# A change to a kernel

A Trainium2 kernel in raw Bass. Each change is traced through the code before it is run; then its result is given, and at the end why.

## The inputs

The reference program's inputs, by name, type and shape:

~~~text
x: float32 [32, 128, 128]
ctx_1024: float32 [32, 128, 128]
L0_xattn_Wq: float32 [128, 128]
L0_xattn_bq: float32 [128]
L0_xattn_Wk: float32 [128, 128]
L0_xattn_bk: float32 [128]
L0_xattn_Wv: float32 [128, 128]
L0_xattn_bv: float32 [128]
L0_xattn_Wo: float32 [128, 128]
L0_xattn_bo: float32 [128]
L0_ffn_gate_w: float32 [8, 128]
L0_ffn_gate_b: float32 [8]
L0_ffn_up_w: float32 [8, 408, 128]
L0_ffn_up_b: float32 [8, 408]
L0_ffn_gp_w: float32 [8, 408, 128]
L0_ffn_gp_b: float32 [8, 408]
L0_ffn_down_w: float32 [8, 128, 408]
L0_ffn_down_b: float32 [8, 128]
L1_xattn_Wq: float32 [128, 128]
L1_xattn_bq: float32 [128]
L1_xattn_Wk: float32 [128, 128]
L1_xattn_bk: float32 [128]
L1_xattn_Wv: float32 [128, 128]
L1_xattn_bv: float32 [128]
L1_xattn_Wo: float32 [128, 128]
L1_xattn_bo: float32 [128]
L1_ffn_wg: float32 [8, 128]
L1_ffn_w1: float32 [8, 256, 128]
L1_ffn_w3: float32 [8, 256, 128]
L1_ffn_w2: float32 [8, 128, 256]
~~~

## The kernel

This version passes the check below. Parts that the changes do not touch are left out, as marked.

~~~python
from contextlib import ExitStack
import concourse.bass as bass
from concourse import mybir
F32 = mybir.dt.float32
# ... lines 5 to 10 stand in the diff
HEADS = 16
HD = D // HEADS
QUADS = 4
GROUPS = HEADS // QUADS
SLOT = 32
ONES = 3 * HD
EXPERTS = 8
EPS = 1e-5
def need(engine, semaphore, count):
    if not isinstance(count, int) or count > 0:
        engine.wait_ge(semaphore, count)
# ... lines 22 to 45 stand in the diff
                        sp.dma_start(X[:], t["x"].rearrange("b p d -> p b d")).then_inc(loaded, 16)
                        sp.wait_ge(loaded, 16)
                    @block.gpsimd
                    def _(pool):
                        nc.gpsimd.memset(QB[:].bitcast(F32), 0.0)
# ... lines 51 to 59 stand in the diff
                half = inner.enter_context(nc.sbuf_tensor(f"half_{tag}", [P, 3, B], F32))
                stats_done = inner.enter_context(nc.semaphore(f"stats_done_{tag}"))
                aggr_done = inner.enter_context(nc.semaphore(f"aggr_done_{tag}"))
                eps_done = inner.enter_context(nc.semaphore(f"eps_done_{tag}"))
                with nc.Block() as block:
                    @block.vector
                    def _(dve):
                        with dve.Fori(0, B) as b:
                            nc.vector.bn_stats(stats[:, b, :], X[:, b, :]).then_inc(stats_done, 1)
                        dve.wait_ge(stats_done, B)
                        V = nc.vector
# ... lines 71 to 82 left out
                    def _(pool):
                        pool.wait_ge(aggr_done, 6)
                        nc.gpsimd.tensor_scalar(rstd[:], rstd[:], 1.0, EPS, ALU.mult,
                                                ALU.add).then_inc(eps_done, 1)
                        pool.wait_ge(eps_done, 1)
                        nc.gpsimd.tensor_tensor(rstd[:], rstd[:], minus_half[:], ALU.pow)
        def attention(layer):
            tag = f"L{layer}"
            scale = (1.0 / D ** 0.5) if layer == 0 else HD ** -0.5
            with ExitStack() as inner:
                def isb(name, shape, dtype=F32):
                    return inner.enter_context(nc.sbuf_tensor(f"{name}_{tag}", shape, dtype))
                def sem(name):
                    return inner.enter_context(nc.semaphore(f"{name}_{tag}"))
# ... lines 97 to 107 left out
                XN = isb("XN", [P, 2, D])
# ... lines 109 to 118 left out
                NM = isb("NM", [P, 2, GROUPS, P])
                MX = isb("MX", [P, 2, HEADS])
                E = isb("E", [P, GROUPS, QUADS, P])
                OS = isb("OS", [P, 2, GROUPS, P])
# ... lines 123 to 125 left out
                bank_t, bank_q, bank_k, bank_o = banks[0], banks[1], banks[2], banks[7]
                bank_s, bank_st = banks[3:5], banks[5:7]
                params_in = sem("params_in")
# ... lines 129 to 132 left out
                xn_ready, xb_ready = sem("xn_ready"), sem("xb_ready")
                t_done, xct_ready = sem("t_done"), sem("xct_ready")
# ... lines 135 to 142 left out
                out_done, x_done = sem("out_done"), sem("x_done")
                N_PARAMS = 10
                def pipeline(engine, step):
                    for n in range(-2, 4):
                        step(n, n % 4)
                    with engine.Fori(0, (B - 8) // 4) as j:
                        for r in range(4):
                            step(4 * j + 4 + r, r)
                    for n in range(B - 4, B + 3):
                        step(n, n % 4)
                def exists(n, ahead):
                    return not isinstance(n, int) or 0 <= n + ahead < B
# ... lines 155 to 158 left out
                with nc.Block() as block:
# ... lines 160 to 172 left out
                        def step(n, r):
                            p, q = r % 2, 1 - r % 2
                            if exists(n, 1):
                                sp.wait_ge(k_ready, n + 2)
                                spread(KB, KS[:, (r + 1) % 4, :, :], q, kb_in)
                            if exists(n, -1):
                                sp.wait_ge(qa_ready, n)
                                spread(QB, QA[:, q, :, :], q, qb_in)
                            if exists(n, 2) and exists(n, 4):
                                sp.wait_ge(t_done, n + 3)
                                sp.dma_start(C[:, p, :], t["ctx"][n + 4]).then_inc(ctx_in[p], 16)
# ... lines 184 to 305 left out
                    def _(act):
# ... lines 307 to 313 left out
                        def step(n, r):
                            p, q = r % 2, 1 - r % 2
                            if exists(n, 1):
                                for bank, Z, b, done, ready, used in ((bank_k, ZK, bk, k_done, zk_ready, k_ready),
# ... lines 318 to 320 left out
                                    for g in range(GROUPS):
                                        ins = nc.scalar.activation(Z[:, q, g, :], bank[:, P * g:P * g + P], ACT.Identity,
                                                                   bias=b[:, g:g + 1])
# ... lines 324 to 345 left out
                    def _(dve):
# ... lines 347 to 352 left out
                        def step(n, r):
# ... lines 354 to 396 left out
                            if mid:
# ... lines 398 to 401 left out
                                nc.vector.tensor_scalar(high.bitcast(F32R), maxima, -1.0, None, ALU.mult).then_inc(nh_ready, 1)
                                dve.wait_ge(nh_ready, n + 1)
                                nc.vector.scalar_tensor_tensor(NM[:, p, :, ONES + 1:P:SLOT].bitcast(F32R), maxima, -1.0,
                                                               high, ALU.mult, ALU.subtract).then_inc(nm_ready, 1)
                            if exists(n, -3):
                                dve.wait_ge(out_done, n - 2)
                                dve.wait_ge(xb_ready, n - 2)
                                nc.vector.tensor_tensor(X[:, n - 3, :], bank_t[:, 0:P], XB[:, q, :],
                                                        ALU.add).then_inc(x_done, 1)
                        pipeline(dve, step)
# ... lines 412 to 424 stand in the diff
                T2 = isb("T2", [P, B, EXPERTS])
                T3 = isb("T3", [P, B, EXPERTS])
                R1 = isb("R1", [P, B])
# ... lines 428 to 438 stand in the diff
                    with engine.Fori(0, (NCH - 2) // 2) as j:
                        for u in range(2):
                            chunk(2 * j + 2 + u, u)
                with nc.Block() as block:
                    @block.sync
# ... lines 444 to 453 stand in the diff
                        def chunk(c, u):
                            pe.wait_ge(xn_ready, 4 * c + 4)
                            need(pe, xt_ready, c - 1)
                            for k in range(4):
                                mm = nc.tensor.transpose(bank_t[u][:, P * k:P * k + P], XN[:, u, k, :], ident[:])
                            mm.then_inc(t_done, 1)
                        chunks(pe, chunk)
                        pe.wait_ge(xt_ready, NCH)
                        for b in range(B):
# ... lines 463 to 468 stand in the diff
                            act.wait_ge(t_done, c + 1)
                            nc.scalar.activation(XT[:, bass.ds(4 * c, 4), :], bank_t[u][:].rearrange("p (k c) -> p k c", k=4),
                                                 ACT.Copy).then_inc(xt_ready, 1)
# ... lines 472 to 497 stand in the diff
                            then(V.tensor_tensor(T1[:], logits, gate_b[:].unsqueeze(1).to_broadcast([P, B, EXPERTS]), ALU.add))
                        else:
                            then(V.tensor_copy(T1[:], logits))
                        then(V.tensor_reduce(R1[:], T1[:], AX_X, ALU.max))
                        V.tensor_tensor(LG[:], T1[:], wide(R1), ALU.subtract).then_inc(exp_in, 1)
# ... lines 503 to 510 left out
                        then(V.scalar_tensor_tensor(T2[:], T3[:], 1.0, T2[:], ALU.is_equal, ALU.mult))
                        then(V.scalar_tensor_tensor(PR[:], T2[:], -2.0, T1[:], ALU.mult, ALU.add))
                        then(V.tensor_reduce(V2[:], PR[:], AX_X, ALU.max))
                        then(V.tensor_tensor(LG[:], PR[:], wide(V2), ALU.is_equal))
# ... lines 515 to 668 stand in the diff
                with nc.Block() as block:
                    @block.sync
                    def _(sp):
                        sp.dma_start(t["out"].rearrange("b p d -> p b d"), X[:]).then_inc(stored, 16)
                        sp.wait_ge(stored, 16)
        load_constants()
        for layer in range(2):
            layer_norm_stats(f"A{layer}")
            attention(layer)
# ... lines 678 to 683 stand in the diff
    a = {k: np.asarray(v) for k, v in inputs.items()}
    out = {"x": a["x"], "ctx": a["ctx_1024"]}
    def heads_out(w):
        v = np.zeros((D, GROUPS, QUADS, SLOT), w.dtype)
        for part in range(3):
# ... lines 689 to 692 left out
        for part in range(3):
# ... lines 694 to 712 left out
    out["L0_gateT"] = a["L0_ffn_gate_w"].T
    out["L1_gateT"] = a["L1_ffn_wg"].T
    out["L0_gateB"] = np.broadcast_to(a["L0_ffn_gate_b"], (P, EXPERTS))
# ... lines 716 to 723 stand in the diff
            full[:F] = dT
# ... lines 725 to 732 stand in the diff
    import concourse.bacc as _bacc
    from concourse import mybir as _mybir
    from concourse.bass_utils import run_bass_kernel_spmd as _run
# ... lines 736 to 740 left out
    shape = inputs["x"].shape
# ... lines 742 to 745 left out
~~~

## The check

Each version is built for the chip and then run in the instruction-level simulator with its race detector on. The run must end, and the outputs must be finite and agree with the reference within bounds. A version can fail by a data race, a semaphore race, a deadlock, NaN or inf, wrong values, a read of memory that it has not written, or a refusal by the build. The simulator fills memory that was never written with NaN and refuses most reads of bytes that still belong to an earlier tile. The race detector takes semaphore waits and drains, with what follows from them, as order. Queue order serves between TensorE's matmuls and transposes, except in the row-tile case below; on another engine it does not order a compute instruction's write after an earlier compute instruction's read, whatever the distance. It also counts as data races, when nothing orders them, two engines on one PSUM bank and 32-partition quadrant, reads included; two matmuls from different row tiles of one tiling mode into one bank and quadrant; and two Pool instructions in which different Q7 cores both read or both write the same 16 partitions, the cores being counted from each operand's start partition. A wait on an engine's compute instruction covers its earlier compute instructions. Most reads of SBUF or PSUM bytes last written under another tensor's name are refused, padding included.

## Change 1, to the kernel above

~~~diff
--- before.py
+++ after.py
@@ -5,6 +5,8 @@
 F32R = mybir.dt.float32r
 ALU = mybir.AluOpType
 ACT = mybir.ActivationFunctionType
+BF16 = mybir.dt.bfloat16
+I32 = mybir.dt.int32
 AX_X = mybir.AxisListType.X
 P = 128
 D = 128
@@ -22,24 +24,36 @@
 def build_program(nc, t):
     B = t["x"].shape[0]
     NCH = B // 4
-    CH = 4 * P
+    TOKENS = B * P
+    SUBTILES = 2 * B + EXPERTS
+    TRASH = 2 * TOKENS
+    ROUND = float(2 ** 23)
     with ExitStack() as ctx:
         def sb(name, shape):
             return ctx.enter_context(nc.sbuf_tensor(name, shape, F32))
         banks = [ctx.enter_context(nc.psum_tensor(f"bank{i}", [P, 512], F32)) for i in range(8)]
         X = sb("X", [P, B, D])
-        XT = sb("XT", [D, B, P])
-        comb = sb("comb", [P, B, EXPERTS])
+        weight = sb("weight", [P, 2, B])
         ident = sb("ident", [P, P])
         mean = sb("mean", [P, B])
         rstd = sb("rstd", [P, B])
         minus_half = sb("minus_half", [P, B])
+        earlier = sb("earlier", [P, P])
+        ones = sb("ones", [P, P])
+        count = sb("count", [P, P])
+        count_p = sb("count_p", [P, 1])
+        index = ctx.enter_context(nc.sbuf_tensor("index", [P, 2, SUBTILES], I32))
+        expert_of = ctx.enter_context(nc.sbuf_tensor("expert_of", [P, SUBTILES], I32))
+        xn_rows = nc.dram_tensor("xn_rows", [TOKENS, D], F32, kind="Internal").ap()
+        results = nc.dram_tensor("results", [TRASH + SUBTILES * P, D], F32, kind="Internal").ap()
         QB = ctx.enter_context(nc.sbuf_tensor("QB", [P, 2, GROUPS, QUADS, P], F32R))
         KB = ctx.enter_context(nc.sbuf_tensor("KB", [P, 2, GROUPS, QUADS, P], F32R))
         def load_constants():
             with ExitStack() as sems:
                 loaded = sems.enter_context(nc.semaphore("loaded_const"))
                 zeroed = sems.enter_context(nc.semaphore("ident_zeroed"))
+                count_i = sems.enter_context(nc.sbuf_tensor("count_i", [P, P], I32))
+                count_pi = sems.enter_context(nc.sbuf_tensor("count_pi", [P, 1], I32))
                 with nc.Block() as block:
                     @block.sync
                     def _(sp):
@@ -51,9 +65,16 @@
                         nc.gpsimd.memset(KB[:].bitcast(F32), 0.0)
                         nc.gpsimd.memset(minus_half[:], -0.5)
                         nc.gpsimd.memset(ident[:], 0.0).then_inc(zeroed, 1)
-                        pool.wait_ge(zeroed, 1)
+                        nc.gpsimd.memset(ones[:], 1.0).then_inc(zeroed, 1)
+                        nc.gpsimd.iota(count_i[:], [[1, P]], base=0, channel_multiplier=0).then_inc(zeroed, 1)
+                        nc.gpsimd.iota(count_pi[:], [[1, 1]], base=1, channel_multiplier=1).then_inc(zeroed, 1)
+                        pool.wait_ge(zeroed, 4)
                         nc.gpsimd.affine_select(out=ident[:], in_=ident[:], compare_op=ALU.not_equal, fill=1.0,
                                                 base=0, pattern=[[-1, P]], channel_multiplier=1)
+                        nc.gpsimd.affine_select(out=earlier[:], in_=ones[:], compare_op=ALU.is_gt, fill=0.0,
+                                                base=0, pattern=[[1, P]], channel_multiplier=-1)
+                        nc.gpsimd.tensor_copy(count[:], count_i[:])
+                        nc.gpsimd.tensor_copy(count_p[:], count_pi[:])
         def layer_norm_stats(tag):
             with ExitStack() as inner:
                 stats = inner.enter_context(nc.sbuf_tensor(f"stats_{tag}", [P, B, 6], F32))
@@ -412,13 +433,14 @@
         def route(layer):
             tag = f"R{layer}"
             with ExitStack() as inner:
-                def isb(name, shape):
-                    return inner.enter_context(nc.sbuf_tensor(f"{name}_{tag}", shape, F32))
+                def isb(name, shape, dtype=F32):
+                    return inner.enter_context(nc.sbuf_tensor(f"{name}_{tag}", shape, dtype))
                 def sem(name):
                     return inner.enter_context(nc.semaphore(f"{name}_{tag}"))
                 gate = isb("gate", [D, EXPERTS])
                 gate_b = isb("gate_b", [P, EXPERTS])
                 XN = isb("XN", [P, 2, 4, D])
+                XT = isb("XT", [D, B, P])
                 LG = isb("LG", [P, B, EXPERTS])
                 PR = isb("PR", [P, B, EXPERTS])
                 T1 = isb("T1", [P, B, EXPERTS])
@@ -428,11 +450,33 @@
                 V1 = isb("V1", [P, B])
                 V2 = isb("V2", [P, B])
                 KEEP = isb("KEEP", [P, B, EXPERTS])
-                bank_t, bank_l = banks[0:2], banks[2]
+                KEEPB = isb("KEEPB", [P, EXPERTS, B])
+                TOT = isb("TOT", [P, EXPERTS, B])
+                BEFORE = isb("BEFORE", [P, EXPERTS, B])
+                OVER = isb("OVER", [P, EXPERTS, B])
+                EDGE = isb("EDGE", [P, B])
+                tiles_of = isb("tiles_of", [P, EXPERTS])
+                tiles_to = isb("tiles_to", [P, EXPERTS])
+                SLOT_OF = isb("SLOT_OF", [P, 2 * B])
+                HI = isb("HI", [P, 2 * B])
+                LO = isb("LO", [P, 2 * B])
+                AT_LO = isb("AT_LO", [P, 2 * B, P], BF16)
+                AT_HI = isb("AT_HI", [P, 2 * B, SUBTILES], BF16)
+                WHO = isb("WHO", [P, 2 * B, 2, SUBTILES], BF16)
+                IDS = isb("IDS", [P, 2, SUBTILES])
+                UNUSED = isb("UNUSED", [P, SUBTILES])
+                ROW = isb("ROW", [P, 2, SUBTILES])
+                PASTEND = isb("PASTEND", [P, SUBTILES])
+                PAST = isb("PAST", [P, SUBTILES, EXPERTS - 1])
+                bank_t, bank_l, bank_r, bank_n, bank_i = banks[0:2], banks[2], banks[3], banks[4], banks[5]
                 params_in = sem("params_in")
                 xn_ready, t_done, xt_ready = sem("xn_ready"), sem("t_done"), sem("xt_ready")
                 lg_done, chain, exp_in, exp_out = sem("lg_done"), sem("chain"), sem("exp_in"), sem("exp_out")
-                keep_ready = sem("keep_ready")
+                keep_ready, picked, counted, placed = sem("keep_ready"), sem("picked"), sem("counted"), sem("placed")
+                rows_out = [sem("rows_out0"), sem("rows_out1")]
+                past_part = sem("past_part")
+                lo_ready, hi_ready, who_ready, ids_done = (sem("lo_ready"), sem("hi_ready"),
+                                                                     sem("who_ready"), sem("ids_done"))
                 def chunks(engine, chunk):
                     for c in range(2):
                         chunk(c, c)
@@ -444,10 +488,27 @@
                     def _(sp):
                         sp.dma_start(gate[:], t[f"L{layer}_gateT"]).then_inc(params_in, 16)
                         sp.dma_start(gate_b[:], t["L0_gateB"]).then_inc(params_in, 16)
+                        rows = xn_rows.rearrange("(b p) d -> p b d", p=P)
+                        def chunk(c, u):
+                            sp.wait_ge(xn_ready, 4 * c + 4)
+                            sp.dma_start(rows[:, bass.ds(4 * c, 4), :], XN[:, u, :, :]).then_inc(rows_out[u], 16)
+                        chunks(sp, chunk)
+                        for u in range(2):
+                            sp.wait_ge(rows_out[u], 16 * NCH // 2)
                     @block.gpsimd
                     def _(pool):
                         nc.gpsimd.memset(KEEP[:, :, 1:EXPERTS], 1.0)
                         nc.gpsimd.memset(KEEP[:, :, 0:1], 0.0).then_inc(keep_ready, 1)
+                        nc.gpsimd.memset(KEEPB[:, :, 1:B], 1.0)
+                        nc.gpsimd.memset(KEEPB[:, :, 0:1], 0.0)
+                        nc.gpsimd.tensor_scalar(PASTEND[:], count[:, 0:SUBTILES], float(P), float(TRASH), ALU.mult,
+                                                ALU.add).then_inc(past_part, 1)
+                        pool.wait_ge(past_part, 1)
+                        nc.gpsimd.tensor_tensor(PASTEND[:], PASTEND[:], count_p[:].to_broadcast([P, SUBTILES]), ALU.add)
+                        nc.gpsimd.tensor_scalar(EDGE[:], count[:, 0:B], float(P), None, ALU.mult).then_inc(keep_ready, 1)
+                        pool.wait_ge(hi_ready, 1)
+                        nc.gpsimd.tensor_tensor(WHO[:, :, 1, :], AT_HI[:],
+                                                count[:, 0:2 * B].unsqueeze(2).to_broadcast([P, 2 * B, SUBTILES]), ALU.mult).then_inc(who_ready, 1)
                     @block.tensor
                     def _(pe):
                         pe.wait_ge(params_in, 32)
@@ -463,6 +524,16 @@
                             mm = nc.tensor.matmul(bank_l[:, EXPERTS * b:EXPERTS * b + EXPERTS], XT[:, b, :], gate[:],
                                                   start=True, stop=True)
                         mm.then_inc(lg_done, 1)
+                        pe.wait_ge(picked, 1)
+                        chosen = T2[:].rearrange("p b e -> p (b e)")
+                        nc.tensor.matmul(bank_r[:, 0:B * EXPERTS], earlier[:], chosen, start=True, stop=True)
+                        nc.tensor.matmul(bank_n[:, 0:B * EXPERTS], ones[:], chosen, start=True, stop=True).then_inc(counted, 1)
+                        pe.wait_ge(lo_ready, 2)
+                        pe.wait_ge(who_ready, 2)
+                        for k in range(2 * B):
+                            mm = nc.tensor.matmul(bank_i[:, 0:2 * SUBTILES], AT_LO[:, k, :], WHO[:, k, :, :],
+                                                  start=(k == 0), stop=(k == 2 * B - 1))
+                        mm.then_inc(ids_done, 1)
                     @block.scalar
                     def _(act):
                         def chunk(c, u):
@@ -472,26 +543,30 @@
                         chunks(act, chunk)
                         act.wait_ge(exp_in, 1)
                         nc.scalar.activation(PR[:], LG[:], ACT.Exp).then_inc(exp_out, 1)
+                        act.wait_ge(hi_ready, 1)
+                        nc.scalar.activation(WHO[:, :, 0, :], AT_HI[:], ACT.Copy, scale=count_p[:]).then_inc(who_ready, 1)
                     @block.vector
                     def _(dve):
                         def chunk(c, u):
                             need(dve, t_done, c - 1)
+                            if not isinstance(c, int) or c >= 2:
+                                dve.wait_ge(rows_out[u], (c - u) * 8)
                             for k in range(4):
                                 nc.vector.tensor_scalar(XN[:, u, k, :], X[:, 4 * c + k, :],
                                                         mean[:, bass.ds(4 * c + k, 1)],
                                                         rstd[:, bass.ds(4 * c + k, 1)], ALU.subtract,
                                                         ALU.mult).then_inc(xn_ready, 1)
                         chunks(dve, chunk)
-                        count = [0]
+                        chained = [0]
                         def then(ins):
-                            count[0] += 1
+                            chained[0] += 1
                             ins.then_inc(chain, 1)
-                            dve.wait_ge(chain, count[0])
+                            dve.wait_ge(chain, chained[0])
                         V = nc.vector
                         def wide(a):
                             return a[:].unsqueeze(2).to_broadcast([P, B, EXPERTS])
                         dve.wait_ge(params_in, 32)
-                        dve.wait_ge(keep_ready, 1)
+                        dve.wait_ge(keep_ready, 2)
                         dve.wait_ge(lg_done, 1)
                         logits = bank_l[:, 0:B * EXPERTS].rearrange("p (b e) -> p b e", e=EXPERTS)
                         if layer == 0:
@@ -515,154 +590,260 @@
                         then(V.tensor_tensor_scan(T3[:].rearrange("p b e -> p (b e)"), KEEP[:].rearrange("p b e -> p (b e)"),
                                                   LG[:].rearrange("p b e -> p (b e)"), 0.0, ALU.mult, ALU.add))
                         then(V.scalar_tensor_tensor(LG[:], T3[:], 1.0, LG[:], ALU.is_equal, ALU.mult))
-                        then(V.tensor_tensor(T2[:], T2[:], LG[:], ALU.add))
-                        then(V.tensor_tensor(V1[:], V1[:], V2[:], ALU.add))
+                        then(V.tensor_copy(PR[:], T2[:]))
+                        V.tensor_tensor(T2[:], T2[:], LG[:], ALU.add).then_inc(picked, 1)
+                        then(V.tensor_tensor(R1[:], V1[:], V2[:], ALU.add))
                         if layer == 0:
-                            then(V.tensor_scalar(V1[:], V1[:], 1e-20, None, ALU.add))
-                        then(V.reciprocal(V2[:], V1[:]))
-                        then(V.tensor_tensor(T1[:], T1[:], T2[:], ALU.mult))
-                        then(V.tensor_tensor(comb[:], T1[:], wide(V2), ALU.mult))
+                            then(V.tensor_scalar(R1[:], R1[:], 1e-20, None, ALU.add))
+                        then(V.reciprocal(R1[:], R1[:]))
+                        then(V.tensor_tensor(weight[:, 0, :], V1[:], R1[:], ALU.mult))
+                        then(V.tensor_tensor(weight[:, 1, :], V2[:], R1[:], ALU.mult))
+                        def flat(a):
+                            return a[:].rearrange("p e b -> p (e b)")
+                        def by_expert(bank):
+                            return bank[:, 0:B * EXPERTS].rearrange("p (b e) -> p e b", e=EXPERTS)
+                        def over_batches(a):
+                            return a[:].unsqueeze(2).to_broadcast([P, EXPERTS, B])
+                        dve.wait_ge(counted, 1)
+                        then(V.tensor_copy(TOT[:], by_expert(bank_n)))
+                        then(V.tensor_tensor_scan(flat(BEFORE), flat(KEEPB), flat(TOT), 0.0, ALU.mult, ALU.add))
+                        then(V.tensor_tensor(OVER[:], BEFORE[:, :, B - 1:B].to_broadcast([P, EXPERTS, B]),
+                                             EDGE[:].unsqueeze(1).to_broadcast([P, EXPERTS, B]), ALU.is_gt))
+                        then(V.tensor_reduce(tiles_of[:], OVER[:], AX_X, ALU.add))
+                        then(V.tensor_tensor_scan(tiles_to[:], ones[:, 0:EXPERTS], tiles_of[:], 0.0, ALU.mult, ALU.add))
+                        then(V.tensor_tensor(BEFORE[:], BEFORE[:], TOT[:], ALU.subtract))
+                        then(V.tensor_tensor(tiles_of[:], tiles_to[:], tiles_of[:], ALU.subtract))
+                        then(V.scalar_tensor_tensor(BEFORE[:], over_batches(tiles_of), float(P), BEFORE[:], ALU.mult, ALU.add))
+                        then(V.tensor_tensor(BEFORE[:], BEFORE[:], by_expert(bank_r), ALU.add))
+                        slots = BEFORE[:].rearrange("p e b -> p b e")
+                        then(V.tensor_tensor(PR[:], PR[:], slots, ALU.mult))
+                        then(V.tensor_tensor(LG[:], LG[:], slots, ALU.mult))
+                        then(V.tensor_reduce(SLOT_OF[:, 0:B], PR[:], AX_X, ALU.add))
+                        then(V.tensor_reduce(SLOT_OF[:, B:2 * B], LG[:], AX_X, ALU.add))
+                        then(V.tensor_scalar(HI[:], SLOT_OF[:], 1.0 / P, -(P - 1) / (2.0 * P), ALU.mult, ALU.add))
+                        then(V.tensor_scalar(HI[:], HI[:], ROUND, None, ALU.add))
+                        then(V.tensor_scalar(HI[:], HI[:], ROUND, None, ALU.subtract))
+                        V.scalar_tensor_tensor(LO[:], HI[:], -float(P), SLOT_OF[:], ALU.mult, ALU.add).then_inc(placed, 1)
+                        V.tensor_tensor(AT_HI[:], count[:, 0:SUBTILES].unsqueeze(1).to_broadcast([P, 2 * B, SUBTILES]),
+                                        HI[:].unsqueeze(2).to_broadcast([P, 2 * B, SUBTILES]), ALU.is_equal).then_inc(hi_ready, 1)
+                        dve.wait_ge(placed, 1)
+                        for c in range(2):
+                            half = slice(B * c, B * c + B)
+                            V.tensor_tensor(AT_LO[:, half, :], count[:].unsqueeze(1).to_broadcast([P, B, P]),
+                                            LO[:, half].unsqueeze(2).to_broadcast([P, B, P]), ALU.is_equal).then_inc(lo_ready, 1)
+                        then(V.tensor_tensor(PAST[:], count[:, 0:SUBTILES].unsqueeze(2).to_broadcast([P, SUBTILES, EXPERTS - 1]),
+                                             tiles_to[:, 0:EXPERTS - 1].unsqueeze(1).to_broadcast([P, SUBTILES, EXPERTS - 1]),
+                                             ALU.is_ge))
+                        then(V.tensor_reduce(UNUSED[:], PAST[:], AX_X, ALU.add))
+                        then(V.tensor_copy(expert_of[:], UNUSED[:]))
+                        dve.wait_ge(ids_done, 1)
+                        then(V.tensor_copy(IDS[:], bank_i[:, 0:2 * SUBTILES].rearrange("p (a k) -> p a k", a=2)))
+                        then(V.tensor_scalar(UNUSED[:], IDS[:, 0, :], 0.5, None, ALU.is_lt))
+                        then(V.scalar_tensor_tensor(IDS[:, 0, :], IDS[:, 1, :], float(P), IDS[:, 0, :], ALU.mult, ALU.add))
+                        then(V.tensor_tensor(ROW[:, 1, :], UNUSED[:], PASTEND[:], ALU.mult))
+                        then(V.scalar_tensor_tensor(ROW[:, 1, :], IDS[:, 0, :], 1.0, ROW[:, 1, :], ALU.subtract, ALU.add))
+                        then(V.tensor_scalar(ROW[:, 0, :], IDS[:, 0, :], TOKENS + 0.5, -float(TOKENS), ALU.is_ge, ALU.mult))
+                        then(V.tensor_tensor(ROW[:, 0, :], ROW[:, 0, :], IDS[:, 0, :], ALU.add))
+                        then(V.tensor_scalar(UNUSED[:], UNUSED[:], count_p[:], -1.0, ALU.mult, ALU.add))
+                        then(V.tensor_tensor(ROW[:, 0, :], ROW[:, 0, :], UNUSED[:], ALU.add))
+                        then(V.tensor_copy(index[:], ROW[:]))
         def experts(layer):
             tag = f"F{layer}"
             tiles, F = (4, 102) if layer == 0 else (2, 128)
+            W = tiles * F
             KD = F + 1 if layer == 0 else F
             with ExitStack() as inner:
-                def isb(name, shape):
-                    return inner.enter_context(nc.sbuf_tensor(f"{name}_{tag}", shape, F32))
+                def isb(name, shape, dtype=F32):
+                    return inner.enter_context(nc.sbuf_tensor(f"{name}_{tag}", shape, dtype))
                 def sem(name):
                     return inner.enter_context(nc.semaphore(f"{name}_{tag}"))
-                gw = isb("gw", [D, EXPERTS, tiles, F])
-                uw = isb("uw", [D, EXPERTS, tiles, F])
+                w_low = isb("w_low", [D, 2, EXPERTS, W], F32R)
+                w_high = isb("w_high", [D, 2, EXPERTS, W], F32R)
                 dw = isb("dw", [KD, EXPERTS, tiles, D])
-                gb = isb("gb", [F, EXPERTS * tiles])
-                ub = isb("ub", [F, EXPERTS * tiles])
-                GS = isb("GS", [P, 2, CH])
-                HP = isb("HP", [P, 2, CH])
-                H = isb("H", [P, 2, tiles, CH])
+                XG = isb("XG", [P, 4, D])
+                XH = isb("XH", [D, 2, P], F32R)
+                XL = isb("XL", [D, 2, P], F32R)
+                GS = isb("GS", [P, 2, W])
+                US = isb("US", [P, 2, W])
+                H = isb("H", [P, 2, W])
+                HT = isb("HT", [P, 2, tiles, P])
+                Y = isb("Y", [P, 4, D])
+                if layer == 0:
+                    bias = isb("bias", [P, 2, EXPERTS, W])
+                    HP = isb("HP", [P, 2, W])
                 params_in, ones_done = sem("params_in"), sem("ones_done")
-                g_done, u_done, gs_ready, hp_ready, h_ready = (sem("g_done"), sem("u_done"), sem("gs_ready"),
-                                                               sem("hp_ready"), sem("h_ready"))
+                high_ready, low_ready = sem("high_ready"), sem("low_ready")
+                xg_in = [sem(f"xg_in{i}") for i in range(4)]
+                y_out = [sem(f"y_out{i}") for i in range(4)]
+                t_done, xh_ready, xl_ready = sem("t_done"), sem("xh_ready"), sem("xl_ready")
+                g_done, u_done, gs_ready, us_ready = sem("g_done"), sem("u_done"), sem("gs_ready"), sem("us_ready")
+                hp_ready, h_ready = sem("hp_ready"), sem("h_ready")
                 if layer == 1:
-                    h_ready = hp_ready
-                y_done, x_done = sem("y_done"), sem("x_done")
-                bank_g, bank_u, bank_y = banks[0:2], banks[2:4], banks[4:6]
-                NT = EXPERTS * tiles
-                n_params = 5 if layer == 0 else 3
+                    h_ready = us_ready
+                ht_done, ht_ready, y_done, y_ready = sem("ht_done"), sem("ht_ready"), sem("y_done"), sem("y_ready")
+                bank_t, bank_ht = banks[0], banks[1]
+                bank_g, bank_u, bank_y = banks[2:4], banks[4:6], banks[6:8]
+                N_PARAMS = 4 if layer == 0 else 3
+                S = SUBTILES
+                def pipeline(engine, step):
+                    for n in range(-1, 8):
+                        step(n, n % 4)
+                    with engine.Fori(0, (S - 12) // 4) as j:
+                        for r in range(4):
+                            step(4 * j + 8 + r, r)
+                    for n in range(S - 4, S + 2):
+                        step(n, n % 4)
+                def exists(n, ahead):
+                    return not isinstance(n, int) or 0 <= n + ahead < S
+                def ring(n, r):
+                    return (n - r) * 4 + 16
                 with nc.Block() as block:
                     @block.sync
                     def _(sp):
-                        sp.dma_start(gw[:], t[f"L{layer}_gpT"]).then_inc(params_in, 16)
-                        sp.dma_start(uw[:], t[f"L{layer}_upT"]).then_inc(params_in, 16)
+                        for i, name in enumerate(("gpT", "upT")):
+                            sp.dma_start(w_low[:, i, :, :].bitcast(F32), t[f"L{layer}_{name}"]).then_inc(params_in, 16)
                         sp.dma_start(dw[:], t[f"L{layer}_downT"]).then_inc(params_in, 16)
                         if layer == 0:
-                            sp.dma_start(gb[:], t["L0_gpB"]).then_inc(params_in, 16)
-                            sp.dma_start(ub[:], t["L0_upB"]).then_inc(params_in, 16)
+                            sp.dma_start(bias[:], t["L0_biasB"]).then_inc(params_in, 16)
                     @block.gpsimd
                     def _(pool):
-                        nc.gpsimd.memset(H[:], 1.0).then_inc(ones_done, 1)
+                        nc.gpsimd.memset(HT[:], 1.0).then_inc(ones_done, 1)
+                        def gather(n):
+                            need(pool, t_done, n - 3)
+                            pool.indirect_dma_start(XG[:, n % 4, :], None, xn_rows,
+                                                    bass.IndirectOffsetOnAxis(index[:, 0, n:n + 1], 0)).then_inc(xg_in[n % 4], 16)
+                        def scatter(n):
+                            pool.wait_ge(y_ready, n + 1)
+                            pool.indirect_dma_start(results, bass.IndirectOffsetOnAxis(index[:, 1, n:n + 1], 0),
+                                                    Y[:, n % 4, :], None).then_inc(y_out[n % 4], 16)
+                        for n in range(S + 3):
+                            if n < S:
+                                gather(n)
+                            if n >= 3 + 3:
+                                scatter(n - 6)
+                        for n in range(S - 3, S):
+                            scatter(n)
+                        for i in range(4):
+                            pool.wait_ge(y_out[i], 16 * S // 4)
                     @block.tensor
                     def _(pe):
-                        pe.wait_ge(params_in, 16 * n_params)
+                        pe.wait_ge(high_ready, 1)
+                        pe.wait_ge(low_ready, 1)
                         pe.wait_ge(ones_done, 1)
-                        def down(c, e, base):
-                            pe.wait_ge(h_ready, base * NT + tiles * (e + 1))
-                            if e >= 2:
-                                pe.wait_ge(x_done, base * EXPERTS + e - 1)
-                            elif not isinstance(base, int) or base:
-                                pe.wait_ge(x_done, base * EXPERTS + e - 1)
-                            for k in range(4):
+                        def step(n, r):
+                            u, v = r % 2, 1 - r % 2
+                            if exists(n, 1):
+                                pe.wait_ge(xg_in[(r + 1) % 4], ring(n + 1, (r + 1) % 4))
+                                need(pe, xl_ready, n + 1)
+                                nc.tensor.transpose(bank_t[:, 0:P], XG[:, (r + 1) % 4, :], ident[:]).then_inc(t_done, 1)
+                            if exists(n, 0):
+                                e = pe.value_load(expert_of[0:1, bass.ds(n, 1)], min_val=0, max_val=EXPERTS - 1)
+                                pe.wait_ge(xl_ready, n + 1)
+                                for i, (bank, free, done) in enumerate(((bank_g[u], gs_ready, g_done),
+                                                                        (bank_u[u], us_ready, u_done))):
+                                    need(pe, free, n - 1)
+                                    for k, (x, w) in enumerate(((XH, w_high), (XL, w_high), (XH, w_low))):
+                                        mm = nc.tensor.matmul(bank[:, 0:W], x[:, u, :], w[:, i, e, :], start=(k == 0), stop=(k == 2))
+                                    mm.then_inc(done, 1)
+                            if exists(n, -2):
+                                e = pe.value_load(expert_of[0:1, bass.ds(n - 2, 1)], min_val=0, max_val=EXPERTS - 1)
+                                pe.wait_ge(ht_ready, n - 1)
+                                need(pe, y_ready, n - 3)
                                 for j in range(tiles):
                                     K = KD if j == 0 else F
-                                    mm = nc.tensor.matmul(bank_y[e % 2][:, P * k:P * k + P],
-                                                          H[0:K, e % 2, j, P * k:P * k + P], dw[0:K, e, j, :],
+                                    mm = nc.tensor.matmul(bank_y[u][:, 0:D], HT[0:K, u, j, :], dw[0:K, e, j, :],
                                                           start=(j == 0), stop=(j == tiles - 1))
-                            mm.then_inc(y_done, 1)
-                        def chunk(c, base):
-                            xs = XT[:, bass.ds(4 * c, 4), :]
-                            for e in range(EXPERTS):
+                                mm.then_inc(y_done, 1)
+                            if exists(n, -1):
+                                pe.wait_ge(h_ready, n)
                                 for j in range(tiles):
-                                    m = e * tiles + j
-                                    first = isinstance(base, int) and base == 0
-                                    if m >= 2 or not first:
-                                        pe.wait_ge(gs_ready, base * NT + m - 1)
-                                    nc.tensor.matmul(bank_g[m % 2][0:F, :], gw[:, e, j, :], xs,
-                                                     start=True, stop=True).then_inc(g_done, 1)
-                                    if m >= 2 or not first:
-                                        pe.wait_ge(hp_ready, base * NT + m - 1)
-                                    nc.tensor.matmul(bank_u[m % 2][0:F, :], uw[:, e, j, :], xs,
-                                                     start=True, stop=True).then_inc(u_done, 1)
-                                if e >= 1:
-                                    down(c, e - 1, base)
-                            down(c, EXPERTS - 1, base)
-                        chunk(0, 0)
-                        with pe.Fori(1, NCH) as c:
-                            chunk(c, c)
+                                    mm = nc.tensor.transpose(bank_ht[0:F, P * j:P * j + P], H[:, v, F * j:F * j + F], ident[:])
+                                mm.then_inc(ht_done, 1)
+                        pipeline(pe, step)
                     @block.scalar
                     def _(act):
-                        if layer == 0:
-                            act.wait_ge(params_in, 16 * n_params)
+                        act.wait_ge(params_in, 16 * N_PARAMS)
                         act.wait_ge(ones_done, 1)
-                        def chunk(c, base):
-                            first = isinstance(base, int) and base == 0
-                            for m in range(NT + 1):
-                                if m < NT:
-                                    act.wait_ge(g_done, base * NT + m + 1)
-                                    if m >= 2 or not first:
-                                        act.wait_ge(hp_ready, base * NT + m - 1)
-                                    if layer == 0:
-                                        nc.scalar.activation(GS[0:F, m % 2, :], bank_g[m % 2][0:F, :], ACT.Identity,
-                                                             bias=gb[:, m:m + 1]).then_inc(gs_ready, 1)
-                                    else:
-                                        nc.scalar.activation(GS[0:F, m % 2, :], bank_g[m % 2][0:F, :],
-                                                             ACT.Silu).then_inc(gs_ready, 1)
-                                if layer == 0 and m >= 1:
-                                    k = m - 1
-                                    e, j = k // tiles, k % tiles
-                                    act.wait_ge(hp_ready, base * NT + k + 1)
-                                    if j == 0 and (e >= 2 or not first):
-                                        act.wait_ge(y_done, base * EXPERTS + e - 1)
-                                    nc.scalar.activation(H[0:F, e % 2, j, :], HP[0:F, k % 2, :],
-                                                         ACT.Silu).then_inc(h_ready, 1)
-                        chunk(0, 0)
-                        with act.Fori(1, NCH) as c:
-                            chunk(c, c)
+                        nc.scalar.activation(w_high[:], w_low[:].bitcast(F32), ACT.Copy).then_inc(high_ready, 1)
+                        def step(n, r):
+                            u, v = r % 2, 1 - r % 2
+                            if exists(n, 1):
+                                act.wait_ge(t_done, n + 2)
+                                need(act, u_done, n)
+                                nc.scalar.activation(XH[:, v, :], bank_t[:, 0:P], ACT.Copy).then_inc(xh_ready, 1)
+                            if layer == 1 and exists(n, 0):
+                                act.wait_ge(g_done, n + 1)
+                                need(act, us_ready, n - 1)
+                                nc.scalar.activation(GS[:, u, :], bank_g[u][:, 0:W], ACT.Silu).then_inc(gs_ready, 1)
+                            if exists(n, -2):
+                                act.wait_ge(y_done, n - 1)
+                                if exists(n, -6):
+                                    act.wait_ge(y_out[(r + 2) % 4], ring(n - 6, (r + 2) % 4))
+                                nc.scalar.activation(Y[:, (r + 2) % 4, :], bank_y[u][:, 0:D], ACT.Copy).then_inc(y_ready, 1)
+                            if exists(n, -1):
+                                act.wait_ge(ht_done, n)
+                                need(act, y_done, n - 2)
+                                nc.scalar.activation(HT[0:F, v, :, :], bank_ht[0:F, 0:tiles * P].rearrange("p (j k) -> p j k", j=tiles),
+                                                     ACT.Copy).then_inc(ht_ready, 1)
+                            if layer == 0 and exists(n, 0):
+                                act.wait_ge(hp_ready, n + 1)
+                                need(act, ht_done, n - 1)
+                                nc.scalar.activation(H[:, u, :], HP[:, u, :], ACT.Silu).then_inc(h_ready, 1)
+                        pipeline(act, step)
                     @block.vector
                     def _(dve):
-                        if layer == 0:
-                            dve.wait_ge(params_in, 16 * n_params)
-                        dve.wait_ge(ones_done, 1)
-                        def update(c, e, base):
-                            dve.wait_ge(y_done, base * EXPERTS + e + 1)
-                            for k in range(4):
-                                if k == 0 and not (isinstance(base, int) and base == 0 and e == 0):
-                                    dve.wait_ge(x_done, base * EXPERTS + e)
-                                ins = nc.vector.scalar_tensor_tensor(
-                                    X[:, 4 * c + k, :], bank_y[e % 2][:, P * k:P * k + P],
-                                    comb[:, 4 * c + k, e:e + 1], X[:, 4 * c + k, :], ALU.mult, ALU.add)
-                            ins.then_inc(x_done, 1)
-                        def chunk(c, base):
-                            first = isinstance(base, int) and base == 0
-                            for m in range(NT):
-                                e, j = m // tiles, m % tiles
-                                dve.wait_ge(gs_ready, base * NT + m + 1)
-                                dve.wait_ge(u_done, base * NT + m + 1)
-                                if layer == 0:
-                                    if m >= 2 or not first:
-                                        dve.wait_ge(h_ready, base * NT + m - 1)
-                                    nc.vector.scalar_tensor_tensor(HP[0:F, m % 2, :], bank_u[m % 2][0:F, :],
-                                                                   ub[:, m:m + 1], GS[0:F, m % 2, :], ALU.add,
-                                                                   ALU.mult).then_inc(hp_ready, 1)
-                                else:
-                                    if j == 0 and (e >= 2 or not first):
-                                        dve.wait_ge(y_done, base * EXPERTS + e - 1)
-                                    nc.vector.tensor_tensor(H[0:F, e % 2, j, :], bank_u[m % 2][0:F, :],
-                                                            GS[0:F, m % 2, :], ALU.mult).then_inc(hp_ready, 1)
-                                if e >= 1 and j == tiles - 1:
-                                    update(c, e - 1, base)
-                            update(c, EXPERTS - 1, base)
-                        chunk(0, 0)
-                        with dve.Fori(1, NCH) as c:
-                            chunk(c, c)
+                        dve.wait_ge(high_ready, 1)
+                        nc.vector.tensor_tensor(w_low[:], w_low[:].bitcast(F32), w_high[:].bitcast(F32),
+                                                ALU.subtract).then_inc(low_ready, 1)
+                        def step(n, r):
+                            u, v = r % 2, 1 - r % 2
+                            if exists(n, 1):
+                                dve.wait_ge(xh_ready, n + 2)
+                                need(dve, u_done, n)
+                                nc.vector.tensor_tensor(XL[:, v, :], bank_t[:, 0:P], XH[:, v, :].bitcast(F32),
+                                                        ALU.subtract).then_inc(xl_ready, 1)
+                            if exists(n, 0) and layer == 0:
+                                e = dve.value_load(expert_of[0:1, bass.ds(n, 1)], min_val=0, max_val=EXPERTS - 1)
+                                dve.wait_ge(g_done, n + 1)
+                                need(dve, hp_ready, n - 1)
+                                nc.vector.tensor_tensor(GS[:, u, :], bank_g[u][:, 0:W], bias[:, 0, e, :], ALU.add).then_inc(gs_ready, 1)
+                                dve.wait_ge(u_done, n + 1)
+                                nc.vector.tensor_tensor(US[:, u, :], bank_u[u][:, 0:W], bias[:, 1, e, :], ALU.add).then_inc(us_ready, 1)
+                                dve.wait_ge(us_ready, n + 1)
+                                need(dve, h_ready, n - 1)
+                                nc.vector.tensor_tensor(HP[:, u, :], GS[:, u, :], US[:, u, :], ALU.mult).then_inc(hp_ready, 1)
+                            if exists(n, 0) and layer == 1:
+                                dve.wait_ge(u_done, n + 1)
+                                dve.wait_ge(gs_ready, n + 1)
+                                need(dve, ht_done, n - 1)
+                                nc.vector.tensor_tensor(H[:, u, :], bank_u[u][:, 0:W], GS[:, u, :], ALU.mult).then_inc(us_ready, 1)
+                        pipeline(dve, step)
+        def combine(layer):
+            QUARTER = B // 4
+            with ExitStack() as inner:
+                R = inner.enter_context(nc.sbuf_tensor(f"R_C{layer}", [P, 2, B, D], F32))
+                landed = [inner.enter_context(nc.semaphore(f"landed{i}_C{layer}")) for i in range(4)]
+                first_done = inner.enter_context(nc.semaphore(f"first_done_C{layer}"))
+                with nc.Block() as block:
+                    @block.sync
+                    def _(sp):
+                        rows = results[0:TRASH].rearrange("(c b p) d -> p c b d", c=2, p=P)
+                        for i in range(4):
+                            for c in range(2):
+                                part = slice(QUARTER * i, QUARTER * i + QUARTER)
+                                sp.dma_start(R[:, c, part, :], rows[:, c, part, :]).then_inc(landed[i], 16)
+                    @block.vector
+                    def _(dve):
+                        for i in range(4):
+                            dve.wait_ge(landed[i], 32)
+                            for c in range(2):
+                                if c == 1:
+                                    dve.wait_ge(first_done, QUARTER * (i + 1))
+                                with dve.Fori(QUARTER * i, QUARTER * i + QUARTER) as b:
+                                    ins = nc.vector.scalar_tensor_tensor(X[:, b, :], R[:, c, b, :], weight[:, c, bass.ds(b, 1)],
+                                                                         X[:, b, :], ALU.mult, ALU.add)
+                                    if c == 0:
+                                        ins.then_inc(first_done, 1)
         def store():
             with ExitStack() as sems:
                 stored = sems.enter_context(nc.semaphore("stored"))
@@ -678,6 +859,7 @@
             layer_norm_stats(f"F{layer}")
             route(layer)
             experts(layer)
+            combine(layer)
         store()
 def _layouts(inputs):
     import numpy as np
@@ -716,8 +898,8 @@
     for n, g, u, dn, tiles in ((0, "L0_ffn_gp_w", "L0_ffn_up_w", "L0_ffn_down_w", 4),
                                (1, "L1_ffn_w1", "L1_ffn_w3", "L1_ffn_w2", 2)):
         F = a[g].shape[1] // tiles
-        out[f"L{n}_gpT"] = a[g].transpose(2, 0, 1).reshape(D, EXPERTS, tiles, F)
-        out[f"L{n}_upT"] = a[u].transpose(2, 0, 1).reshape(D, EXPERTS, tiles, F)
+        out[f"L{n}_gpT"] = a[g].transpose(2, 0, 1)
+        out[f"L{n}_upT"] = a[u].transpose(2, 0, 1)
         dT = a[dn].transpose(2, 0, 1).reshape(tiles, F, EXPERTS, D).transpose(1, 2, 0, 3)
         if n == 0:
             full = np.zeros((F + 1, EXPERTS, tiles, D), dT.dtype)
@@ -725,8 +907,7 @@
             full[F, :, 0, :] = a["L0_ffn_down_b"]
             dT = full
         out[f"L{n}_downT"] = dT
-    out["L0_gpB"] = a["L0_ffn_gp_b"].reshape(EXPERTS * 4, 102).T
-    out["L0_upB"] = a["L0_ffn_up_b"].reshape(EXPERTS * 4, 102).T
+    out["L0_biasB"] = np.broadcast_to(np.stack([a["L0_ffn_gp_b"], a["L0_ffn_up_b"]]), (P, 2, EXPERTS, a["L0_ffn_gp_b"].shape[1]))
     return {k: np.ascontiguousarray(v) for k, v in out.items()}
 def kernel(**inputs):
     import numpy as _np
~~~

### Trace

1. Hunks in order.
   - Constants: BF16, I32; TOKENS = 128B, SUBTILES S = 2B+8, TRASH = 2·TOKENS, `ROUND = float(2 ** 23)`. New SBUF `weight`, `earlier`, `ones`, `count`, `count_p`, `index`, `expert_of`; DRAM `xn_rows`, `results`. `XT` becomes local to route and `comb` goes.
   - `load_constants`: iotas, a select and copies on Pool, with `zeroed` up to 4.
   - `route`: buffers that turn the top-2 choice into sorted rows; banks 3, 4 and 5; semaphores `rows_out`, `picked`, `counted`, `placed`, `lo_ready`, `hi_ready`, `who_ready`, `ids_done`.
   - `experts`: gather, split-F32R matmuls, scatter; all eight banks; rings of 4 and 2.
   - `combine`: reads `results` and updates X.
   - `_layouts`: weight reshapes, `L0_biasB`.

2. Constants. The four increments of `zeroed` all come from Pool; `pool.wait_ge(zeroed, 4)` precedes the selects and copies. `earlier[p,i]` is 1 where i−p > 0. `count` holds the column number and `count_p` holds p+1 (`base=1`). Closed.

3. Row store. `rows_out[u]` is waited at `(c - u) * 8`: c=2 gives 16, c=3 with u=1 gives 16, c=4 gives 32. That is one DMA per earlier chunk of the slot. SP ends with `16 * NCH // 2`, so `xn_rows` is complete before the experts block gathers. PE's reads of XN are covered by `need(dve, t_done, c - 1)`.

4. Are Pool's helper tensors ordered for DVE? PASTEND is written, waited through `past_part`, rewritten, and EDGE then raises `keep_ready` to 2; `dve.wait_ge(keep_ready, 2)` covers the earlier Pool instructions. WHO's halves are written by ACT and Pool after `hi_ready`; PE waits `who_ready` 2 and `lo_ready` 2. Banks 3, 4 and 5 are each read only after `counted` or `ids_done`. Closed.

5. Are slot numbers right? Matmul with `earlier` counts p < m; `ones` gives totals per batch. BEFORE becomes 128·(first tile of the expert) + the count in earlier batches + the rank in the batch. The first expert with tokens starts at tile 0, so global slots run from 0. The first token of the first nonempty expert gets slot 0 whatever the data.

6. HI must be slot // 128. The lines:
   `V.tensor_scalar(HI[:], SLOT_OF[:], 1.0 / P, -(P - 1) / (2.0 * P), ALU.mult, ALU.add)`
   `V.tensor_scalar(HI[:], HI[:], ROUND, None, ALU.add)`
   `V.tensor_scalar(HI[:], HI[:], ROUND, None, ALU.subtract)`
   For slot 128h + l the first gives h + (l − 63.5)/128, within 0.4961 of h. Does adding 2^23 round to an integer for every such value?
   - Slot 128 (h=1, l=0): 0.5039. The sum lies above 2^23, where fp32 spacing is 1, so it rounds to 2^23+1 and HI = 1. Right.
   - Slot 700 (h=5, l=60): 4.973 goes to 5. Right.
   - Slot 127: 0.496 goes to 0. Right.
   - Slot 0: −0.49609375. The sum is 8388607.50390625, below 2^23, where fp32 spacing is 0.5. The neighbours are 8388607.5 and 8388608, and the nearer is 8388607.5. Subtracting gives −0.5, not 0.
   - Slot 31: −0.2539 also goes to −0.5. Slot 32: −0.2461 goes to 0.
   The Trainium skill's VectorE page gives FP32 internal compute, and HI is an F32 tensor, so each result is held in fp32 between the instructions. Slots 0 to 31, as many as are occupied, get HI = −0.5.

7. Follow slot 0. LO = −0.5·(−128) + 0 = 64. AT_LO marks 64, but AT_HI compares −0.5 with the integers 0 to S−1 and marks nothing. Both WHO parts are zero for this entry, so bank_i receives nothing from it and IDS at slot 0 stays 0. `UNUSED` is 1 there, ROW 1 becomes PASTEND − 1 = TRASH + 128·0 + 0, and the scatter sends that row to the trash area. No other slot carries this entry's id.

8. What does the lost entry leave? Its destination would have been c·TOKENS + token in `results`. Used slots write id−1 for their own distinct ids and unused slots write at TRASH or beyond. So that row is never written in layer 0. `combine` reads `results[0:TRASH]` whole into R and adds R·weight to X. The simulator fills unwritten memory with NaN, so R has NaN rows, and X takes NaN in layer 0. Does a refusal of the read come first? The DRAM bytes had no earlier tile's data, so the fill is what the DMA reads.

9. The other index arithmetic. With id = 1 + token + c·TOKENS, the last c=0 id is TOKENS, below TOKENS+0.5; ROW 0 lies in 0..TOKENS−1, and unused slots gather row p. bf16 holds p+1 ≤ 128 and k exactly. `expert_of` counts how many of seven `tiles_to` are passed, 0 to 7, which fits `max_val`.

10. Experts, gather and scatter. `gather(n)` waits t_done n−3, the transpose of tile n−4 that last read the slot. Scatters 0..S−4 come in the first loop and S−3..S−1 in the second. ACT writes Y for tile n−2 after y_out of tile n−6: at n=6, ring(0,0) = 16; at n=8, ring(2,2) = 16; at n=10, ring(4,0) = 32. Scatter(n−6) follows gather(n), which needs only tile n−4 transposed, so no cycle forms.

11. Experts, step order. PE at n does transpose n+1 (xl_ready n+1), gate and up n (gs_ready n−1, us_ready n−1 for the two-bank rings), down n−2 (ht_ready n−1, y_ready n−3), and the H transpose n−1 (h_ready n). At n=0 the thresholds at or below zero are skipped by `need`. At n=8, bank 1 was read for tile 6 by ht_ready 7, waited before tile 7's transposes overwrite it. ACT's XH and DVE's XL wait u_done n, after the last matmul reading tile n−1. DVE reads bank 0 only after xh_ready. At n=S and n=S+1 only the tails remain. Every wait points to an earlier part of the same step or an earlier step, so no deadlock.

12. Legality and space. W is 408 or 256, within 512 columns; 2S fits one bank where S ≤ 128, as the `count` slice needs. Experts' layer 0 SBUF is about 118 KB plus roughly 35 KB persistent outside X, and X is 512B bytes: room remains. HT row 102 keeps the memset 1.0, since ACT writes rows 0 to 101. DMA never names PSUM, and Pool names none.

13. Combine. Each quarter waits 32 for its two DMAs; c=1 waits `first_done` QUARTER·(i+1). Ordered. Whether the detector resolves indirect scatters in flight to their real rows, which are distinct, is not shown by the printed lines.

14. Weighing: the certain fault is the rounding in step 6, since slot 0 is always occupied and −0.496 + 2^23 falls in the half-spaced range. Up to 32 entries vanish and their result rows stay unwritten. The first symptom forecast is NaN, in R and then X in layer 0's combine. A report as an unwritten read is the nearest alternative; a detector objection to the scatters is less likely.

Verdict before the run: it produces NaN or inf (chance of passing: 5 in 100).

### Result

The version produced NaN or inf.

~~~text
NonfiniteError: results has 768 nan elements, 0.5859375%
~~~

## Trying a fix

Step 6 found this fault: adding `ROUND` sends slots 0 to 31 to HI = −0.5. As step 8 says, their rows of `results` stay unwritten. The 768 elements are six rows of D = 128. The constant must keep sums of either sign where fp32 spacing is 1.

~~~diff
--- before.py
+++ after.py
@@ -28,5 +28,5 @@
     SUBTILES = 2 * B + EXPERTS
     TRASH = 2 * TOKENS
-    ROUND = float(2 ** 23)
+    ROUND = float(3 * 2 ** 22)
     with ExitStack() as ctx:
         def sb(name, shape):
~~~

The new constant is 12582912, midway between 2^23 and 2^24. A sum with −0.496 or with any tile number below SUBTILES stays where fp32 spacing is 1, so slot 0 gets HI = 0 and every occupied slot keeps its entry. The constant is exact in fp32, and no buffer or wait changes. The remaining risk is a later fault that the NaN hid: a race in `combine`, indirect-DMA ordering or the output bounds in layer 1. The waits traced for those hold, so passing is likely. Chance of passing: 85 in 100.

The patched version stopped with an error in the simulator.

~~~text
RuntimeError: Attempt to wait on semaphore #100 hi_ready_R1 but uncleared and last updated by loaded_const
~~~

### A second try, on top of the first

The first fault is gone: no NaN is reported, and a semaphore fault that the stop in layer 0 hid now shows. Semaphore #100 served `loaded_const` first; in layer 1 it is handed out again as `hi_ready_R1`, still holding its count. Each `sem` call takes a new semaphore per layer. Change 1 raised the totals: `route` takes 19, `experts` 25 and `combine` 5 per layer, so the supply likely ran out in `route(1)`, with about 35 semaphores still to come. Offsetting one wait would leave the others. One repair is to take fewer, with no wait resting on leftovers. The counts that layer 0 leaves in these functions are known, so both layers can share 46 semaphores, with layer 1 waiting above those counts. `chain`, `exp_in` and `exp_out` stay separate because lines near them are left out.

~~~diff
--- before.py
+++ after.py
@@ -29,5 +29,31 @@
     TRASH = 2 * TOKENS
     ROUND = float(3 * 2 ** 22)
+    left = {}
+    def later(engine, layer):
+        class Front:
+            Fori = engine.Fori
+            def wait_ge(semaphore, count):
+                base = layer * left.get(id(semaphore), 0)
+                return engine.wait_ge(semaphore, count + base if base else count)
+        return Front
     with ExitStack() as ctx:
+        lasting = {}
+        def share(kind, names, count):
+            for name in names.split():
+                lasting[kind, name] = ctx.enter_context(nc.semaphore(f"{name}_{kind}"))
+                left[id(lasting[kind, name])] = count
+        share("R", "params_in", 32)
+        share("R", "xn_ready", B)
+        share("R", "t_done xt_ready", NCH)
+        share("R", "rows_out0 rows_out1", 16 * NCH // 2)
+        share("R", "keep_ready lo_ready who_ready", 2)
+        share("R", "lg_done picked counted placed past_part hi_ready ids_done", 1)
+        share("F", "params_in", 64)
+        share("F", "ones_done high_ready low_ready", 1)
+        share("F", "xg_in0 xg_in1 xg_in2 xg_in3 y_out0 y_out1 y_out2 y_out3", 16 * SUBTILES // 4)
+        share("F", "t_done xh_ready xl_ready g_done u_done gs_ready us_ready hp_ready h_ready", SUBTILES)
+        share("F", "ht_done ht_ready y_done y_ready", SUBTILES)
+        share("C", "landed0 landed1 landed2 landed3", 32)
+        share("C", "first_done", B)
         def sb(name, shape):
             return ctx.enter_context(nc.sbuf_tensor(name, shape, F32))
@@ -437,4 +463,6 @@
                     return inner.enter_context(nc.sbuf_tensor(f"{name}_{tag}", shape, dtype))
                 def sem(name):
+                    if ("R", name) in lasting:
+                        return lasting["R", name]
                     return inner.enter_context(nc.semaphore(f"{name}_{tag}"))
                 gate = isb("gate", [D, EXPERTS])
@@ -487,4 +515,7 @@
                     @block.sync
                     def _(sp):
+                        front = later(sp, layer)
+                        front.dma_start = sp.dma_start
+                        sp = front
                         sp.dma_start(gate[:], t[f"L{layer}_gateT"]).then_inc(params_in, 16)
                         sp.dma_start(gate_b[:], t["L0_gateB"]).then_inc(params_in, 16)
@@ -498,4 +529,5 @@
                     @block.gpsimd
                     def _(pool):
+                        pool = later(pool, layer)
                         nc.gpsimd.memset(KEEP[:, :, 1:EXPERTS], 1.0)
                         nc.gpsimd.memset(KEEP[:, :, 0:1], 0.0).then_inc(keep_ready, 1)
@@ -512,4 +544,5 @@
                     @block.tensor
                     def _(pe):
+                        pe = later(pe, layer)
                         pe.wait_ge(params_in, 32)
                         def chunk(c, u):
@@ -537,4 +570,5 @@
                     @block.scalar
                     def _(act):
+                        act = later(act, layer)
                         def chunk(c, u):
                             act.wait_ge(t_done, c + 1)
@@ -548,4 +582,5 @@
                     @block.vector
                     def _(dve):
+                        dve = later(dve, layer)
                         def chunk(c, u):
                             need(dve, t_done, c - 1)
@@ -657,5 +692,5 @@
                     return inner.enter_context(nc.sbuf_tensor(f"{name}_{tag}", shape, dtype))
                 def sem(name):
-                    return inner.enter_context(nc.semaphore(f"{name}_{tag}"))
+                    return lasting["F", name]
                 w_low = isb("w_low", [D, 2, EXPERTS, W], F32R)
                 w_high = isb("w_high", [D, 2, EXPERTS, W], F32R)
@@ -708,4 +743,7 @@
                     @block.gpsimd
                     def _(pool):
+                        front = later(pool, layer)
+                        front.indirect_dma_start = pool.indirect_dma_start
+                        pool = front
                         nc.gpsimd.memset(HT[:], 1.0).then_inc(ones_done, 1)
                         def gather(n):
@@ -728,4 +766,7 @@
                     @block.tensor
                     def _(pe):
+                        front = later(pe, layer)
+                        front.value_load = pe.value_load
+                        pe = front
                         pe.wait_ge(high_ready, 1)
                         pe.wait_ge(low_ready, 1)
@@ -763,4 +804,5 @@
                     @block.scalar
                     def _(act):
+                        act = later(act, layer)
                         act.wait_ge(params_in, 16 * N_PARAMS)
                         act.wait_ge(ones_done, 1)
@@ -793,4 +835,7 @@
                     @block.vector
                     def _(dve):
+                        front = later(dve, layer)
+                        front.value_load = dve.value_load
+                        dve = front
                         dve.wait_ge(high_ready, 1)
                         nc.vector.tensor_tensor(w_low[:], w_low[:].bitcast(F32), w_high[:].bitcast(F32),
@@ -823,6 +868,6 @@
             with ExitStack() as inner:
                 R = inner.enter_context(nc.sbuf_tensor(f"R_C{layer}", [P, 2, B, D], F32))
-                landed = [inner.enter_context(nc.semaphore(f"landed{i}_C{layer}")) for i in range(4)]
-                first_done = inner.enter_context(nc.semaphore(f"first_done_C{layer}"))
+                landed = [lasting["C", f"landed{i}"] for i in range(4)]
+                first_done = lasting["C", "first_done"]
                 with nc.Block() as block:
                     @block.sync
@@ -836,8 +881,8 @@
                     def _(dve):
                         for i in range(4):
-                            dve.wait_ge(landed[i], 32)
+                            dve.wait_ge(landed[i], 32 * (layer + 1))
                             for c in range(2):
                                 if c == 1:
-                                    dve.wait_ge(first_done, QUARTER * (i + 1))
+                                    dve.wait_ge(first_done, B * layer + QUARTER * (i + 1))
                                 with dve.Fori(QUARTER * i, QUARTER * i + QUARTER) as b:
                                     ins = nc.vector.scalar_tensor_tensor(X[:, b, :], R[:, c, b, :], weight[:, c, bass.ds(b, 1)],
~~~

The shared semaphores are taken once, so 46 fewer are drawn, more than the 35 or so counted past the wrap. Each starts layer 1 at its known final count, and `later` adds that count after `need` has skipped thresholds at or below zero. A wrong final count would deadlock layer 1 or let a wait pass early. Other risks are a supply smaller than inferred, a rule against carrying counts between blocks, and a later numerical fault. Passing is more likely than not. Chance of passing: 68 in 100.

The patched version passed the check.

The pass confirms both repairs under the checker: rounding is cured, and 46 semaphores serve both layers; the patched version was not run on a chip. The supply size was inferred, since it rests on left-out lines. The "35 or so" can be counted on printed lines: from `hi_ready_R1` on, `route`, `experts`, `combine` and `store` take 3 + 25 + 5 + 1 = 34. No overlap is given up, but a third layer would break `later`, since `params_in` ends at 64, then adds 48. `attention` and `layer_norm_stats` still draw new semaphores per layer. The rounding repair was run alone in the first try and stopped at the semaphore fault; the semaphore repair was not run alone.

## Why change 1 failed

The deciding rule is fp32 spacing: 0.5 just below 2^23, 1 from 2^23 to 2^24. FP32 compute is from the VectorE page of the Trainium skill, the F32 tensors from the code. By that arithmetic a chip would also lose those expert results and add whatever the unwritten rows hold (not run).

The second rule comes from the run's message: a wait is refused on a semaphore that was handed out again and not cleared since its earlier use. A count left over could let such a wait pass before its own increment.

Before the change nothing was rounded to a tile number: `comb` weighted every expert's output in place. `route` took 9 semaphores per layer, `experts` 9 and `combine` did not exist, so the supply likely lasted.

The trace in hindsight. Step 6 decided the first fault: "Subtracting gives −0.5, not 0", with the boundary rightly between slots 31 and 32; steps 7 and 8 carried it to the unwritten rows. Step 8 had R and X take NaN, and step 14 placed the first symptom "in R and then X"; the message names `results`, the source of the copy, so the report came at the read. It settles step 8's doubt in favour of a NaN report at that read over a report as an unwritten read. Step 13's doubt about the scatters raises no objection in the patched version, under the checker only. The trace did not weigh semaphore reuse across layers, which stopped the first try; step 1 lists the new semaphores of `route`, all but `past_part`, and none of `experts` or `combine`, and counts none over both layers.

To carry over. Where a kernel rounds by adding and subtracting a large fp32 constant, check negative inputs too: at 2^23 the sum falls into half-integer spacing, while 3·2^22 keeps spacing 1 on both sides for values below 2^22 in magnitude. Where a change adds semaphores, count them over all layers, since a reused one may still hold its old count.
